# Category-conditioned linear, then top-1 routed expert feed-forward with residual

A Trainium2 kernel in Tile, and a series of changes to it. Each change is traced through the code, then its result is given.

For each of the four batches, `linear` multiplies the tokens by the category's weight matrix with seven block products (k = 1 to 7) per 512-token half, adds the bias on VectorE, and stores the result to `xc_dram` over the SP queue. Beside it, `router`, `choose` and `rank` compute logits, the winning expert, its gate and each token's rank, and scatter gate and token index into the DRAM table `slots`, which is read back as `table`. The second phase gathers the tokens of each expert, runs `first_layer` over four groups of hidden columns and then `second_layer`, again with seven products, and scatters gated rows plus the residual into `out`. PE and SP run in the order written, inside `tc.manual_schedule`, and the other engines are ordered by the scheduler through tile dependencies. PSUM banks and SBUF tiles rotate through tags with few slots, so PE and SP order decides whether a slot is freed in time.

## The reference

~~~python
import numpy as np
import jax
import jax.numpy as jnp
def _softmax(x, axis=-1):
    return jax.nn.softmax(x, axis=axis)
def _gelu(x):
    return jax.nn.gelu(x, approximate=True)
def _silu(x):
    return jax.nn.silu(x)
def _sigmoid(x):
    return jax.nn.sigmoid(x)
def _layernorm(x, axis=-1, eps=1e-05):
    m = jnp.mean(x, axis=axis, keepdims=True)
    v = jnp.var(x, axis=axis, keepdims=True)
    return (x - m) / jnp.sqrt(v + eps)
def _scatter_add(tgt, idx, src, axis=0):
    return tgt.at[idx].add(src)
def _segment_sum(src, seg, n):
    return jax.ops.segment_sum(src, seg, n)
kernel_name = 'mk_adaln_ffn_d1_seqx_r2_eb3615'
def setup_inputs(seed: int=0):
    np.random.seed(seed)
    _w = jnp.asarray
    def _rec_inputs():
        import jax
        import jax.numpy as jnp
        _rk = jax.random.key(seed)
        x = -0.0003929 + 0.9999 * jax.random.normal(jax.random.fold_in(_rk, 1), (4, 1024, 512), jnp.float32)
        _lenS = 1024 - jax.random.randint(jax.random.fold_in(_rk, 7), (4,), 0, max(1, 1024 // 4) + 1, jnp.int32)
        _lenS2 = 1024 - jax.random.randint(jax.random.fold_in(_rk, 8), (4,), 0, max(1, 1024 // 4) + 1, jnp.int32)
        itok_B_0_63 = jax.random.randint(jax.random.fold_in(_rk, 11), (4,), 0, 64, jnp.int32)
        return (x, itok_B_0_63)
    x, itok_B_0_63 = _rec_inputs()
    def _L0_cond_setup():
        import jax, jax.numpy as jnp
        import numpy as np
        NUM_CATEGORIES = 64
        INPUT_DIM = 512
        HIDDEN_DIM = 512
        B = 128
        S = 64
        key = jax.random.key(seed)
        kx, kc, kw = jax.random.split(key, 3)
        x = jax.random.normal(kx, (B, S, INPUT_DIM), dtype=jnp.float32)
        cat_ids = jax.random.randint(kc, (B,), 0, NUM_CATEGORIES, dtype=jnp.int32)
        W = 0.02 * jax.random.normal(kw, (NUM_CATEGORIES, INPUT_DIM, HIDDEN_DIM), dtype=jnp.float32)
        b = jnp.zeros((NUM_CATEGORIES, HIDDEN_DIM), dtype=jnp.float32)
        return {'x': x, 'cat_ids': cat_ids, 'W': W, 'b': b}
    _L0_cond_all = _L0_cond_setup()
    _L0_cond_in = {k: v for k, v in _L0_cond_all.items() if k in ('W', 'b')}
    del _L0_cond_all
    def _L0_ffn_setup():
        import math
        import jax, jax.numpy as jnp
        import numpy as np
        B, S, D, F, E = (8, 1024, 512, 2048, 8)
        CAPACITY_FACTOR = 1.0
        key = jax.random.key(seed)
        k1, k2, k3, k4 = jax.random.split(key, 4)
        x = jax.random.normal(k1, (B, S, D), dtype=jnp.float32)
        Wr = jax.random.normal(k2, (D, E), dtype=jnp.float32) * (1.0 / math.sqrt(D))
        W1 = jax.random.normal(k3, (E, D, F), dtype=jnp.float32) * (1.0 / math.sqrt(D))
        W2 = jax.random.normal(k4, (E, F, D), dtype=jnp.float32) * (1.0 / math.sqrt(F))
        return {'x': x, 'Wr': Wr, 'W1': W1, 'W2': W2}
    _L0_ffn_all = _L0_ffn_setup()
    _L0_ffn_in = {k: v for k, v in _L0_ffn_all.items() if k in ('Wr', 'W1', 'W2')}
    del _L0_ffn_all
    return {'x': x, 'itok_B_0_63': itok_B_0_63, 'L0_cond_W': _L0_cond_in['W'], 'L0_cond_b': _L0_cond_in['b'], 'L0_ffn_Wr': _L0_ffn_in['Wr'], 'L0_ffn_W1': _L0_ffn_in['W1'], 'L0_ffn_W2': _L0_ffn_in['W2']}
def reference(x, itok_B_0_63, L0_cond_W, L0_cond_b, L0_ffn_Wr, L0_ffn_W1, L0_ffn_W2):
    import jax
    import jax.numpy as jnp
    def _L0_cond_ref(x, cat_ids, W, b):
        import jax, jax.numpy as jnp
        import numpy as np
        NUM_CATEGORIES = 64
        INPUT_DIM = 512
        HIDDEN_DIM = 512
        B = 128
        S = 64
        selected_W = W[cat_ids]
        selected_b = b[cat_ids]
        out = jnp.einsum('bsd,bdh->bsh', x, selected_W) + selected_b[:, None, :]
        return out
    def _L0_ffn_ref(x, Wr, W1, W2):
        import math
        import jax, jax.numpy as jnp
        import numpy as np
        B, S, D, F, E = (8, 1024, 512, 2048, 8)
        CAPACITY_FACTOR = 1.0
        b, s, d = x.shape
        t = b * s
        cap = max(math.ceil(t * CAPACITY_FACTOR / E), 1)
        xf = x.reshape(t, d)
        probs = jax.nn.softmax(xf.astype(jnp.float32) @ Wr, axis=-1)
        eidx = jnp.argmax(probs, axis=-1)
        p_tok = jnp.take_along_axis(probs, eidx[:, None], axis=1)[:, 0]
        onehot = jax.nn.one_hot(eidx, E, dtype=jnp.int32)
        rank_all = jnp.cumsum(onehot, axis=0) - onehot
        rank = jnp.take_along_axis(rank_all, eidx[:, None], axis=1)[:, 0]
        keep = rank < cap
        slot = jnp.where(keep, rank, cap)
        dispatch = jnp.zeros((E, cap + 1), dtype=jnp.int32).at[eidx, slot].set(jnp.arange(t, dtype=jnp.int32))
        valid = jnp.zeros((E, cap + 1), dtype=bool).at[eidx, slot].set(keep)
        dispatch = dispatch[:, :cap]
        valid = valid[:, :cap]
        xe = xf[dispatch]
        h = jnp.maximum(jnp.einsum('ecd,edf->ecf', xe, W1), 0.0)
        ye = jnp.einsum('ecf,efd->ecd', h, W2)
        pe = p_tok[dispatch]
        ye = ye * (pe * valid.astype(ye.dtype))[:, :, None]
        y = jnp.zeros((t, d), dtype=x.dtype).at[dispatch.reshape(-1)].add(ye.reshape(E * cap, d).astype(x.dtype))
        return y.reshape(b, s, d)
    x = x + _L0_ffn_ref(_L0_cond_ref(x, itok_B_0_63, L0_cond_W, L0_cond_b), L0_ffn_Wr, L0_ffn_W1, L0_ffn_W2)
    return x
_drawn_inputs = setup_inputs
def setup_inputs(seed=0):
    import zlib
    import numpy as np
    out = dict(_drawn_inputs(seed))
    spreads = {'L0_cond_b': (0.0, 0.1)}
    factors = {}
    for name, (base, spread) in spreads.items():
        noise = np.random.default_rng([zlib.crc32(name.encode()), seed]).standard_normal(out[name].shape)
        drawn = base * np.exp(spread * noise) if base else spread * noise
        out[name] = jnp.asarray(drawn.astype(out[name].dtype))
    for name, factor in factors.items():
        out[name] = (out[name] * factor).astype(out[name].dtype)
    return out
~~~

## The kernel

This version passes the check below.

~~~python
from contextlib import ExitStack
import concourse.bass as bass
import concourse.tile as tile
from concourse import mybir
from concourse.masks import make_identity, make_upper_triangular
from concourse._compat import with_exitstack
F32 = mybir.dt.float32
I32 = mybir.dt.int32
AF = mybir.ActivationFunctionType
ALU = mybir.AluOpType
AX = mybir.AxisListType
PSUM = bass.MemoryType.PSUM
DRAM = bass.MemoryType.DRAM
P = 128
FAR = 8192.0
@with_exitstack
def kernel_body(
    ctx: ExitStack,
    tc: tile.TileContext,
    x: bass.AP,
    cat: bass.AP,
    cond_w: bass.AP,
    cond_b: bass.AP,
    wr: bass.AP,
    w1: bass.AP,
    w2: bass.AP,
    out: bass.AP,
):
    nc = tc.nc
    B, S, D = x.shape
    NCAT = cond_w.shape[0]
    E, _, F = w1.shape
    T = B * S
    CAP = -(-T // E)
    KC = D // P
    NT = T // P
    GT = S // P
    XT = 4
    CT = XT * P
    HT = CT // 2
    SC = CAP // P
    HK = KC // 2
    HC = SC // 2
    HD = D // 2
    HB = 2
    NG = F // (2 * HB * P)
    W1G = 3
    NS = E * SC
    Q = 32
    ROW = 2
    xf = x.rearrange("b s d -> (b s) d")
    of = out.rearrange("b s d -> (b s) d")
    const = ctx.enter_context(tc.tile_pool(name="const", bufs=1))
    dram = ctx.enter_context(tc.tile_pool(name="dram", bufs=1, space=DRAM))
    w1p = ctx.enter_context(tc.tile_pool(name="w1p", bufs=W1G))
    xg = ctx.enter_context(tc.tile_pool(name="xg", bufs=SC))
    def keep_warm(pool, n):
        ps = pool.tile([P, D], F32, tag="t", name="ps_idle")
        for _ in range(n):
            nc.tensor.matmul(ps, lhsT=idle[:, 0:P], rhs=idle, start=True, stop=True)
    latest = [None]
    def behind(f, *at):
        with tc.issue_after(latest[0].ins):
            f(*at)
    def unordered(group, ins):
        tc.declare_no_dep(ins.ins, group=group, reason="distinct rows")
        tc.add_to_no_dep_group(group, ins.ins)
    cat_sb = const.tile([1, B], I32, name="cat_sb")
    nc.sync.dma_start(out=cat_sb, in_=cat.unsqueeze(0))
    ident = const.tile([P, P], F32, name="ident")
    make_identity(nc, ident)
    idle = const.tile([P, D], F32, name="idle")
    nc.vector.memset(idle, 0.0)
    wr_sb = const.tile([P, KC, Q], F32, name="wr_sb")
    nc.vector.memset(wr_sb, 0.0)
    nc.scalar.dma_start(
        out=wr_sb[:, :, 0:E], in_=wr.rearrange("(kc p) e -> p kc e", p=P)
    )
    zeros = const.tile([P, T * ROW // P], F32, name="zeros")
    nc.vector.memset(zeros, 0.0)
    slots = dram.tile([T, ROW], F32, name="slots")
    nc.scalar.dma_start(out=slots.rearrange("(p s) r -> p (s r)", p=P), in_=zeros)
    before = const.tile([P, P], F32, name="before")
    make_upper_triangular(nc, before, diag=False)
    ones = const.tile([P, P], F32, name="ones")
    nc.gpsimd.memset(ones, 1.0)
    def counted(name, shape, pattern, base=0, per_partition=0):
        whole = const.tile(shape, I32, name=f"{name}_i")
        nc.gpsimd.iota(whole, pattern=pattern, base=base, channel_multiplier=per_partition)
        real = const.tile(shape, F32, name=name)
        nc.vector.tensor_copy(real, whole)
        return real
    near = counted("near", [P, NT], [[P, NT]], base=-int(FAR), per_partition=1)
    first = counted("first", [P, E], [[-1, E]], base=E)
    carry = const.tile([P, E], F32, name="carry")
    nc.vector.memset(carry, 0.0)
    wrc = [const.tile([P, KC, Q], F32, name=f"wrc_{b}") for b in range(B)]
    for t in wrc:
        nc.vector.memset(t, 0.0)
    xc_dram = [dram.tile([T, HD], F32, name=f"xc{j}_dram") for j in range(2)]
    table = const.tile([P, SC, E, ROW], F32, name="table")
    src_row = const.tile([P, NS], I32, name="src_row")
    dst_row = const.tile([P, NS], I32, name="dst_row")
    BANK = {1: "x", 2: "z", 3: "y", 4: "x", 5: "y", 6: "x", 7: "x"}
    OPENS = (1, 2, 5)
    LAST = {"x": 4, "y": 3, "z": 2}
    banks = {}
    def bank(pool, key, k, shape, name, bufs):
        tag = BANK[k]
        if k in OPENS:
            at = "_".join(str(n) for n in key)
            banks[key, tag] = pool.tile(shape, F32, tag=tag, bufs=bufs, name=f"{name}{tag}_{at}")
        return banks[key, tag]
    def sums(eng, a11, a12, a21, a22, s1, s2, s4):
        eng.tensor_tensor(s1, a21, a22, ALU.add)
        eng.tensor_tensor(a21, a11, a21, ALU.subtract)
        eng.tensor_tensor(s2, s1, a11, ALU.subtract)
        eng.tensor_tensor(s4, a12, s2, ALU.subtract)
    def differences(eng, b11, b12, b21, b22, t1, t2, t4):
        eng.tensor_tensor(t1, b12, b11, ALU.subtract)
        eng.tensor_tensor(b12, b22, b12, ALU.subtract)
        eng.tensor_tensor(t2, b22, t1, ALU.subtract)
        eng.tensor_tensor(t4, b21, t2, ALU.subtract)
    w1s, w2s = {}, {}
    def load_w1(e, g):
        t = w1p.tile([P, 7, HK, HB * P], F32, tag="w1", name=f"w1_{e}_{g}")
        for half in range(2):
            f = half * F // 2 + g * HB * P
            nc.sync.dma_start(
                out=t[:, 2 * half : 2 * half + 2, :, :].rearrange("p a k f -> p (a k) f"),
                in_=w1[e, :, f : f + HB * P].rearrange("(k p) f -> p k f", p=P),
            )
        w1s[e, g] = t
    def sum_w1(e, g):
        sums(nc.vector, *(w1s[e, g][:, k, :, :] for k in range(7)))
    with (
        tc.tile_pool(name="xin", bufs=3) as xin,
        tc.tile_pool(name="cw", bufs=2) as cwp,
        tc.tile_pool(name="wt", bufs=1) as wtp,
        tc.tile_pool(name="xt", bufs=4) as xtp,
        tc.tile_pool(name="xs", bufs=2) as xsp,
        tc.tile_pool(name="rt", bufs=2) as rt,
        tc.tile_pool(name="parts", bufs=1) as parts,
        tc.tile_pool(name="ps_l", bufs=1, space=PSUM) as ps_l,
        tc.tile_pool(name="ps_t", bufs=2, space=PSUM) as ps_t,
        tc.tile_pool(name="ps_x", bufs=1, space=PSUM) as ps_x,
    ):
        cond, xrows, xT, xS, wT, logits, routed = {}, {}, {}, {}, {}, {}, {}
        def load_batch(b):
            n = nc.sync.value_load(cat_sb[0:1, b : b + 1], min_val=0, max_val=NCAT - 1)
            w = cwp.tile([P, KC, D], F32, tag="cw", bufs=3, name=f"cw_{b}")
            nc.sync.dma_start(
                out=w,
                in_=cond_w[bass.ds(n, 1), :, :].rearrange("o (kc p) h -> p (o kc) h", p=P),
            )
            bias = cwp.tile([P, D], F32, tag="cb", bufs=3, name=f"cb_{b}")
            nc.sync.dma_start(
                out=bias, in_=cond_b[bass.ds(n, 1), :].to_broadcast([P, D])
            )
            bias_t = cwp.tile([P, KC], F32, tag="cbt", bufs=3, name=f"cbt_{b}")
            nc.sync.dma_start(
                out=bias_t, in_=cond_b[bass.ds(n, 1), :].rearrange("o (kc p) -> p (o kc)", p=P)
            )
            b11, b12, b21, b22 = (
                w[:, i * HK : (i + 1) * HK, j * HD : (j + 1) * HD]
                for i in range(2)
                for j in range(2)
            )
            wd = cwp.tile([P, 4, HK, HD], F32, tag="wd", name=f"wd_{b}")
            t1, t2, t3, t4 = (wd[:, k, :, :] for k in range(4))
            later_sums[b] = (b11, b12, b21, b22, t1, t2, t3, t4)
            cond[b] = (w, bias, bias_t, {1: b11, 2: b21, 3: b22, 4: t4, 5: t1, 6: t2, 7: t3})
        later_sums = {}
        def sum_w(b):
            b11, b12, b21, b22, t1, t2, t3, t4 = later_sums.pop(b)
            nc.vector.tensor_tensor(t1, b12, b11, ALU.subtract)
            nc.vector.tensor_tensor(t2, b22, t1, ALU.subtract)
            nc.vector.tensor_tensor(t3, b22, b12, ALU.subtract)
            nc.vector.tensor_tensor(t4, b21, t2, ALU.subtract)
        def load_x(c):
            t = xin.tile([P, XT, D], F32, tag="x", name=f"x_{c}")
            nc.sync.dma_start(
                out=t,
                in_=xf[c * CT : (c + 1) * CT, :].rearrange("(j p) d -> p j d", p=P),
            )
            xrows[c] = t
        def transpose_x(b, i):
            c, j = b * 2 + i // XT, i % XT
            if j == 0:
                xT[c] = xtp.tile([P, KC, CT], F32, tag="xT", name=f"xT_{c}")
            ps = ps_t.tile([P, KC, P], F32, tag="t", name=f"ps_xT_{c}_{j}")
            for kc in range(KC):
                nc.tensor.transpose(ps[:, kc, :], xrows[c][:, j, kc * P : (kc + 1) * P], ident)
            nc.scalar.copy(xT[c][:, :, j * P : (j + 1) * P], ps)
            if j == XT - 1:
                a11, a12, a21, a22 = (
                    xT[c][:, k * HK : (k + 1) * HK, half * HT : (half + 1) * HT]
                    for half in range(2)
                    for k in range(2)
                )
                t = xsp.tile([P, 4, HK, HT], F32, tag="xs", name=f"xs_{c}")
                s1, s2, s3, s4 = (t[:, k, :, :] for k in range(4))
                nc.vector.tensor_tensor(s1, a21, a22, ALU.add)
                nc.vector.tensor_tensor(s2, s1, a11, ALU.subtract)
                nc.vector.tensor_tensor(s3, a11, a21, ALU.subtract)
                nc.vector.tensor_tensor(s4, a12, s2, ALU.subtract)
                xS[c] = {1: a11, 2: a12, 3: s4, 4: a22, 5: s1, 6: s2, 7: s3}
        def transpose_w(b, hc):
            if hc == 0:
                wT[b] = wtp.tile([P, KC, D], F32, tag="wT", name=f"wT_{b}")
            ps = ps_t.tile([P, KC, P], F32, tag="t", name=f"ps_wT_{b}_{hc}")
            for kc in range(KC):
                nc.tensor.transpose(
                    ps[:, kc, :], cond[b][0][:, kc, hc * P : (hc + 1) * P], ident
                )
            nc.scalar.copy(wT[b][:, hc, :].rearrange("p (k n) -> p k n", n=P), ps)
        sums_of = {}
        def through(b):
            ps = ps_l.tile([P, D], F32, tag="m", name=f"ps_wr_{b}")
            for hc in range(KC):
                nc.tensor.matmul(
                    ps[hc * Q : (hc + 1) * Q, :],
                    lhsT=wr_sb[:, hc, :],
                    rhs=wT[b][:, hc, :],
                    start=True,
                    stop=True,
                )
            part = parts.tile([P, D], F32, tag="part", bufs=2, name=f"part_w_{b}")
            nc.scalar.copy(part, ps)
            ps = ps_l.tile([P, 1], F32, tag="n", name=f"ps_off_{b}")
            for hc in range(KC):
                nc.tensor.matmul(
                    ps[hc * Q : (hc + 1) * Q, :],
                    lhsT=wr_sb[:, hc, :],
                    rhs=cond[b][2][:, hc : hc + 1],
                    start=True,
                    stop=True,
                )
            off = rt.tile([P, 1], F32, tag="off", name=f"off_{b}")
            nc.vector.tensor_copy(off, ps)
            sums_of[b] = (part, off)
        def summed(into, part, name):
            n = D // P
            ps = ps_l.tile([P, n, P], F32, tag="n", name=name)
            for j in range(n):
                nc.tensor.transpose(ps[:, j, :], part[:, j * P : (j + 1) * P], ident)
            nc.vector.tensor_reduce(
                into, ps.rearrange("p j (g q) -> p j q g", q=Q)[:, :, 0:E, :], AX.X, ALU.add
            )
        def through_summed(b):
            summed(wrc[b][:, :, 0:E], sums_of[b][0], f"ps_wrT_{b}")
        def router(b, half):
            c = b * 2 + half
            ps = ps_l.tile([P, CT], F32, tag="m", name=f"ps_lT_{c}")
            for kc in range(KC):
                nc.tensor.matmul(
                    ps[kc * Q : (kc + 1) * Q, :],
                    lhsT=wrc[b][:, kc, :],
                    rhs=xT[c][:, kc, :],
                    start=True,
                    stop=True,
                )
            part = parts.tile([P, CT], F32, tag="part", bufs=2, name=f"part_{c}")
            nc.scalar.activation(part, ps, AF.Identity, bias=sums_of[b][1])
            logits[c] = part
        def router_summed(b, half):
            if half == 0:
                logits[b, "all"] = rt.tile([P, GT, E], F32, tag="lg", name=f"lg_{b}")
            lg = logits[b, "all"]
            c = b * 2 + half
            summed(lg[:, half * XT : (half + 1) * XT, :], logits.pop(c), f"ps_l_{c}")
        def over_experts(ap):
            return ap.unsqueeze(2).to_broadcast([P, GT, E])
        def choose(b):
            lg = logits.pop((b, "all"))
            top = rt.tile([P, GT], F32, tag="top", name=f"top_{b}")
            nc.vector.tensor_reduce(top, lg, AX.X, ALU.max)
            won = rt.tile([P, GT, E], F32, tag="won", name=f"won_{b}")
            nc.vector.tensor_tensor(won, lg, over_experts(top), ALU.is_equal)
            nc.vector.tensor_tensor(
                won, won, first.unsqueeze(1).to_broadcast([P, GT, E]), ALU.mult
            )
            best = rt.tile([P, GT], F32, tag="best", name=f"best_{b}")
            nc.vector.tensor_reduce(best, won, AX.X, ALU.max)
            hot = rt.tile([P, GT, E], F32, tag="hot", name=f"hot_{b}")
            nc.vector.tensor_tensor(hot, won, over_experts(best), ALU.is_equal)
            past = rt.tile([P, GT, E], F32, tag="past", name=f"past_{b}")
            nc.vector.tensor_copy(past[:, 0, :], carry)
            for j in range(1, GT):
                nc.vector.tensor_tensor(
                    past[:, j, :], past[:, j - 1, :], hot[:, j - 1, :], ALU.add
                )
            nc.vector.tensor_tensor(carry, past[:, GT - 1, :], hot[:, GT - 1, :], ALU.add)
            ex = rt.tile([P, GT, E], F32, tag="ex", name=f"ex_{b}")
            nc.vector.tensor_tensor(ex, lg, over_experts(top), ALU.subtract)
            nc.scalar.activation(ex, ex, AF.Exp)
            total = rt.tile([P, GT], F32, tag="total", name=f"total_{b}")
            nc.vector.tensor_reduce(total, ex, AX.X, ALU.add)
            row = rt.tile([P, GT, ROW], F32, tag="row", bufs=B, name=f"row_{b}")
            nc.vector.reciprocal(row[:, :, 0], total)
            nc.vector.tensor_copy(row[:, :, 1], near[:, b * GT : (b + 1) * GT])
            routed[b] = (hot, past, best, row)
        def rank(b):
            hot, past, best, row = routed.pop(b)
            rk = ps_l.tile([P, GT, E], F32, tag="n", name=f"rk_{b}")
            nc.tensor.matmul(rk, lhsT=before, rhs=hot, start=True, stop=False)
            nc.tensor.matmul(rk, lhsT=ones, rhs=past, start=False, stop=True)
            own = rt.tile([P, GT, E], F32, tag="own", name=f"own_{b}")
            nc.vector.tensor_tensor(own, rk, hot, ALU.mult)
            r = rt.tile([P, GT], F32, tag="r", name=f"r_{b}")
            nc.vector.tensor_reduce(r, own, AX.X, ALU.add)
            over = rt.tile([P, GT], F32, tag="over", name=f"over_{b}")
            nc.vector.tensor_scalar(over, r, float(CAP), FAR, ALU.is_ge, ALU.mult)
            at = rt.tile([P, GT], F32, tag="at", name=f"at_{b}")
            nc.vector.scalar_tensor_tensor(at, r, float(E), best, ALU.mult, ALU.subtract)
            dest = rt.tile([P, GT], I32, tag="dest", bufs=B, name=f"dest_{b}")
            nc.vector.scalar_tensor_tensor(dest, at, float(E), over, ALU.add, ALU.add)
            for j in range(GT):
                unordered(
                    "slots",
                    nc.gpsimd.indirect_dma_start(
                        out=slots,
                        out_offset=bass.IndirectOffsetOnAxis(ap=dest[:, j : j + 1], axis=0),
                        in_=row[:, j, :],
                        in_offset=None,
                        bounds_check=T - 1,
                        oob_is_err=False,
                    ),
                )
        def linear(b, g, k):
            key = ("lin", b, g)
            c = b * 2 + g
            if (b, g, k) == (B - 1, 1, 5):
                banks[key, "y"] = ps_l.tile([P, 2, HD], F32, tag="m", name="xcy_last")
                ps = banks[key, "y"]
            else:
                ps = bank(ps_x, key, k, [P, 2, HD], "xc", bufs=2 if BANK[k] == "x" else 1)
            _, bias, _, right = cond[b]
            for j in range(2):
                for kc in range(HK):
                    nc.tensor.matmul(
                        ps[:, j, :],
                        lhsT=xS[c][k][:, kc, j * P : (j + 1) * P],
                        rhs=right[k][:, kc, :],
                        start=(k in OPENS and j == 0 and kc == 0),
                        stop=(k == LAST[BANK[k]] and j == 1 and kc == HK - 1),
                        skip_group_check=True,
                    )
            def plus_bias(into, half):
                nc.vector.tensor_tensor(
                    into,
                    ps,
                    bias[:, half * HD : (half + 1) * HD].unsqueeze(1).to_broadcast([P, 2, HD]),
                    ALU.add,
                )
            def done(t, i, j):
                at = c * CT + i * HT
                nc.sync.dma_start(
                    out=xc_dram[j][at : at + HT, :].rearrange("(j p) d -> p j d", p=P),
                    in_=t,
                )
            if k in (1, 6, 7):
                banks[key, k] = parts.tile(
                    [P, 2, HD], F32, tag=f"s{k}", bufs=2, name=f"s{k}_{b}_{g}"
                )
                plus_bias(banks[key, k], 0 if k == 1 else 1)
            if k in (2, 3):
                t = banks.pop((key, 1 if k == 2 else 6))
                latest[0] = nc.vector.tensor_tensor(t, ps, t, ALU.add)
                done(t, 0, int(k == 3))
            if k == (7 if b < B - 1 else 5):
                t = banks.pop((key, 7))
                nc.vector.tensor_tensor(t, banks[key, "y"], t, ALU.add)
                done(t, 1, 1)
            if k == 4:
                t = parts.tile([P, 2, HD], F32, tag="c", bufs=2, name=f"xc10_{c}")
                plus_bias(t, 0)
                done(t, 1, 0)
        ORDER = (
            [(0, k) for k in (1, 2, 6, 5, 7)]
            + [(1, 1), (0, 4), (0, 3)]
            + [(1, k) for k in (6, 5, 7, 2, 4, 3)]
        )
        ORDERS = [ORDER] * (B - 1) + [
            [(g, k) for g in range(2) for k in (1, 2, 6, 7, 4)]
            + [(g, k) for k in (5, 3) for g in range(2)]
        ]
        X, WT, WM, WS = transpose_x, transpose_w, through, through_summed
        R, RS = router, router_summed
        beside = {
            (0, 0): [(sum_w, 0), (WM, 0)],
            (0, 1): [(X, 0, 4), (X, 0, 5), (WS, 0)],
            (0, 2): [(X, 0, 6), (X, 0, 7), (R, 0, 0)],
            (0, 3): [(WT, 1, 0)],
            (0, 4): [(WT, 1, 1), (RS, 0, 0)],
            (0, 5): [(WT, 1, 2), (R, 0, 1)],
            (0, 6): [(WT, 1, 3)],
            (0, 7): [(X, 1, 0), (WM, 1), (RS, 0, 1), (choose, 0)],
            (0, 8): [(X, 1, 1), (behind, sum_w, 1)],
            (0, 9): [(X, 1, 2), (WS, 1)],
            (0, 10): [(X, 1, 3)],
            (0, 11): [(X, 1, 4), (R, 1, 0)],
            (0, 12): [(X, 1, 5), (rank, 0)],
            (0, 13): [(X, 1, 6), (X, 1, 7), (RS, 1, 0)],
            (1, 0): [(R, 1, 1), (WT, 2, 0)],
            (1, 1): [(WT, 2, 1)],
            (1, 2): [(RS, 1, 1), (choose, 1), (WT, 2, 2)],
            (1, 3): [(WT, 2, 3)],
            (1, 4): [(X, 2, 0), (WM, 2)],
            (1, 5): [(X, 2, 1), (rank, 1)],
            (1, 6): [(X, 2, 2), (WS, 2)],
            (1, 7): [(X, 2, 3)],
            (1, 8): [(X, 2, 4), (R, 2, 0)],
            (1, 9): [(X, 2, 5), (behind, sum_w, 2)],
            (1, 10): [(X, 2, 6), (RS, 2, 0)],
            (1, 11): [(X, 2, 7)],
            (1, 12): [(R, 2, 1), (WT, 3, 0)],
            (1, 13): [(WT, 3, 1)],
            (2, 0): [(WT, 3, 2), (RS, 2, 1), (choose, 2)],
            (2, 1): [(X, 3, 0), (WT, 3, 3)],
            (2, 2): [(X, 3, 1), (WM, 3)],
            (2, 3): [(X, 3, 2), (rank, 2)],
            (2, 4): [(X, 3, 3), (WS, 3)],
            (2, 5): [(X, 3, 4)],
            (2, 6): [(X, 3, 5), (R, 3, 0)],
            (2, 7): [(X, 3, 6), (X, 3, 7)],
            (2, 8): [(R, 3, 1), (RS, 3, 0)],
            (2, 9): [(behind, sum_w, 3)],
            (2, 10): [(RS, 3, 1), (choose, 3)],
            (2, 11): [(behind, sum_w1, 0, 0)],
            (3, 0): [(rank, 3)],
            (3, 5): [(behind, sum_w1, 0, 1)],
            (3, 9): [(behind, sum_w1, 0, 2)],
        }
        loads = {
            (0, 0): [(load_x, 3)],
            (0, 2): [(load_x, 4)],
            (0, 11): [(load_x, 5)],
            (1, 0): [(load_batch, 3), (load_x, 6)],
            (1, 5): [(load_w1, 0, 0)],
            (1, 8): [(load_x, 7)],
            (1, 12): [(load_w1, 0, 1)],
            (2, 3): [(load_w1, 0, 2)],
        }
        with tc.manual_schedule(engines={mybir.EngineType.PE, mybir.EngineType.SP}):
            load_x(0)
            load_batch(0)
            load_x(1)
            load_batch(1)
            load_x(2)
            load_batch(2)
            keep_warm(ps_t, 6)
            for i in range(XT):
                transpose_x(0, i)
            for hc in range(KC):
                transpose_w(0, hc)
            for b in range(B):
                for i, (g, k) in enumerate(ORDERS[b]):
                    linear(b, g, k)
                    for f, *at in loads.get((b, i), []) + beside.get((b, i), []):
                        f(*at)
            keep_warm(ps_t, 2)
        nc.scalar.dma_start(
            out=table.rearrange("p c e r -> p (c e r)"),
            in_=slots.rearrange("(p s) r -> p (s r)", p=P),
        )
        token = table[:, :, :, 1].rearrange("p c e -> p e c")
        for row, *ops in ((src_row, float(T - 1), ALU.add, ALU.min), (dst_row, None, ALU.add)):
            nc.gpsimd.tensor_scalar(
                row.rearrange("p (e c) -> p e c", c=SC), token, FAR, *ops
            )
    xep = ctx.enter_context(tc.tile_pool(name="xep", bufs=1, reuse_waits="tile"))
    snap = ctx.enter_context(tc.tile_pool(name="snap", bufs=1, reuse_waits="tile"))
    xr = ctx.enter_context(tc.tile_pool(name="xr", bufs=SC, reuse_waits="tile"))
    rowp = ctx.enter_context(tc.tile_pool(name="rowp", bufs=2, reuse_waits="tile"))
    hp = ctx.enter_context(tc.tile_pool(name="hp", bufs=NG, reuse_waits="tile"))
    w2p = ctx.enter_context(tc.tile_pool(name="w2p", bufs=1, reuse_waits="tile"))
    ps_e = ctx.enter_context(tc.tile_pool(name="ps_e", bufs=2, space=PSUM, reuse_waits="tile"))
    ps_p = ctx.enter_context(tc.tile_pool(name="ps_p", bufs=2, space=PSUM, reuse_waits="tile"))
    rows, residual, xes, hs = {}, {}, {}, {}
    def load_w2(e):
        names = ("b11", "b12", "b21", "b22", "t1", "t2", "t4")
        t = {k: w2p.tile([P, NG * HB, D // 2], F32, tag=k, name=f"w2_{k}_{e}") for k in names}
        for k in ("b11", "b21", "b12", "b22"):
            i, j = int(k[1]) - 1, int(k[2]) - 1
            nc.sync.dma_start(
                out=t[k],
                in_=w2[
                    e, i * F // 2 : (i + 1) * F // 2, j * D // 2 : (j + 1) * D // 2
                ].rearrange("(m p) d -> p m d", p=P),
            )
        w2s[e] = t
    def sum_w2(e, part):
        m = slice(part * NG * HB // 2, (part + 1) * NG * HB // 2)
        names = ("b11", "b12", "b21", "b22", "t1", "t2", "t4")
        differences(nc.vector, *(w2s[e][k][:, m, :] for k in names))
    def gather(e, pool, sources, into, at):
        n = D // len(sources)
        for j, source in enumerate(sources):
            for c in range(SC):
                if j == 0:
                    into[e * SC + c] = pool.tile(
                        [P, D], F32, tag="rows", name=f"rows_{e * SC + c}"
                    )
                nc.gpsimd.indirect_dma_start(
                    out=into[e * SC + c][:, j * n : (j + 1) * n],
                    out_offset=None,
                    in_=source,
                    in_offset=bass.IndirectOffsetOnAxis(ap=at[:, c : c + 1], axis=0),
                )
    def fetch(e):
        at = rowp.tile([P, 2 * SC], I32, tag="at", name=f"at_{e}")
        n = min(2 * SC, NS - e * SC)
        nc.vector.tensor_copy(at[:, 0:n], src_row[:, e * SC : e * SC + n])
        gather(e, xr, [xf], residual, at[:, 0:SC])
        if e + 1 < E:
            gather(e + 1, xg, xc_dram, rows, at[:, SC : 2 * SC])
    def transpose_rows(e, c, parts=range(2)):
        if e not in xes:
            xes[e] = xep.tile([P, 7, HK, HC * P], F32, tag="xe", name=f"xe_{e}")
        t = xes[e]
        r = rows[e * SC + c]
        half, at = divmod(c, HC)
        n = len(parts)
        lo = parts[0] * HK
        ps = ps_e.tile([P, KC, P], F32, tag="t", name=f"ps_e_{e}_{c}_{lo}")
        for kc in range(n * HK):
            nc.tensor.transpose(ps[:, kc, :], r[:, (lo + kc) * P : (lo + kc + 1) * P], ident)
        nc.vector.tensor_copy(
            t[
                :, 2 * half + parts[0] : 2 * half + parts[0] + n, :, at * P : (at + 1) * P
            ].rearrange("p b k n -> p (b k) n"),
            ps[:, 0 : n * HK, :],
        )
        if c == SC - 1:
            b11, b21, b12, b22, t1, t2, t4 = (t[:, k, :, :] for k in range(7))
            if 0 in parts:
                nc.vector.tensor_tensor(t1, b12, b11, ALU.subtract)
            if 1 in parts:
                nc.vector.tensor_tensor(t2, b22, t1, ALU.subtract)
                nc.vector.tensor_tensor(b12, b22, b12, ALU.subtract)
                nc.vector.tensor_tensor(t4, b21, t2, ALU.subtract)
    LEFT = {1: 0, 2: 1, 3: 6, 4: 3, 5: 4, 6: 5, 7: 2}
    RIGHT1 = {1: 0, 2: 1, 3: 3, 4: 6, 5: 4, 6: 5, 7: 2}
    RIGHT2 = {1: "b11", 2: "b21", 3: "b22", 4: "t4", 5: "t1", 6: "t2", 7: "b12"}
    def first_layer(e, g, k):
        key = (1, e, g)
        ps = bank(ps_p, key, k, [P, HB, HC * P], "h", bufs=2)
        for j in range(HB):
            for kc in range(HK):
                nc.tensor.matmul(
                    ps[:, j, :],
                    lhsT=w1s[e, g][:, LEFT[k], kc, j * P : (j + 1) * P],
                    rhs=xes[e][:, RIGHT1[k], kc, :],
                    start=(k in OPENS and j == 0 and kc == 0),
                    stop=(k == LAST[BANK[k]] and j == HB - 1 and kc == HK - 1),
                    skip_group_check=True,
                )
        if k == 1:
            hs[e, g] = hp.tile([P, 7, HB, HC * P], F32, tag="h", name=f"h_{e}_{g}")
        h = hs[e, g]
        if k in (1, 6, 7):
            banks[key, k] = snap.tile(
                [P, HB, HC * P], F32, tag=f"s{k}", bufs=1 + (k == 1), name=f"s{k}_{e}_{g}"
            )
            nc.scalar.copy(banks[key, k], ps)
        def total(into, ps, part):
            latest[0] = nc.vector.tensor_tensor(into, ps, part, ALU.add)
            nc.scalar.activation(into, into, AF.Relu)
        if k == 2:
            total(h[:, 0, :, :], ps, banks.pop((key, 1)))
        if k == 7:
            total(h[:, 3, :, :], banks[key, "y"], banks.pop((key, 7)))
        if k == 4:
            nc.scalar.activation(h[:, 1, :, :], ps, AF.Relu)
        if k == 3:
            total(h[:, 2, :, :], ps, banks.pop((key, 6)))
            sums(nc.vector, *(h[:, i, :, :] for i in range(7)))
    def second_layer(e, k):
        key = (2, e)
        ps = bank(ps_p, key, k, [P, HC, HD], "y", bufs=2)
        def add(ps, half, at, part):
            n = e * SC + half * HC + at
            row = residual[n][:, part * HD : (part + 1) * HD]
            nc.vector.scalar_tensor_tensor(
                row, ps[:, at, :], table[:, half * HC + at, e, 0:1], row, ALU.mult, ALU.add
            )
        for at in range(HC):
            for m in range(NG * HB):
                nc.tensor.matmul(
                    ps[:, at, :],
                    lhsT=hs[e, m // HB][:, LEFT[k], m % HB, at * P : (at + 1) * P],
                    rhs=w2s[e][RIGHT2[k]][:, m, :],
                    start=(k in OPENS and at == 0 and m == 0),
                    stop=(k == LAST[BANK[k]] and at == HC - 1 and m == NG * HB - 1),
                    skip_group_check=True,
                )
            if k in (1, 2):
                add(ps, 0, at, 0)
            if k in (6, 3):
                add(ps, 0, at, 1)
            if k == 7:
                add(ps, 1, at, 1)
                add(banks[key, "y"], 1, at, 1)
            if k == 4:
                add(ps, 1, at, 0)
            if k in (3, 4):
                n = e * SC + (k == 4) * HC + at
                unordered(
                    "out",
                    nc.gpsimd.indirect_dma_start(
                        out=of,
                        out_offset=bass.IndirectOffsetOnAxis(ap=dst_row[:, n : n + 1], axis=0),
                        in_=residual.pop(n),
                        in_offset=None,
                        bounds_check=T - 1,
                        oob_is_err=False,
                    )
                )
    def between(e, g):
        if g > 0:
            first_layer(e, g - 1, 4)
            first_layer(e, g - 1, 3)
            ahead = e * NG + g - 1 + W1G
            if ahead < E * NG:
                load_w1(*divmod(ahead, NG))
            if ahead > W1G and ahead <= E * NG:
                behind(sum_w1, *divmod(ahead - 1, NG))
        if g >= 2:
            behind(sum_w2, e, g - 2)
        if g == 1:
            behind(fetch, e)
        if e == 0 and g > 0:
            if g == 1:
                load_w2(0)
            q = slice((g - 1) * T // (NG - 1) // P * P, g * T // (NG - 1) // P * P)
            nc.sync.dma_start(out=of[q, :], in_=xf[q, :])
    with tc.manual_schedule(engines={mybir.EngineType.PE, mybir.EngineType.SP}):
        gather(0, xg, xc_dram, rows, src_row)
        for k, part in ((1, [0]), (5, [0]), (2, [1])):
            for c in range(SC):
                transpose_rows(0, c, part)
                if (k, c) in ((1, HC - 1), (5, SC - 1), (2, HC - 1)):
                    for g in range(2):
                        first_layer(0, g, k)
        for e in range(E):
            for g in range(NG):
                if e == 0 and g < 2:
                    between(e, g)
                    first_layer(e, g, 6)
                    first_layer(e, g, 7)
                    continue
                first_layer(e, g, 1)
                first_layer(e, g, 2)
                between(e, g)
                first_layer(e, g, 6)
                first_layer(e, g, 5)
                first_layer(e, g, 7)
            second_layer(e, 1)
            first_layer(e, NG - 1, 4)
            first_layer(e, NG - 1, 3)
            if (e + 1) * NG - 1 + W1G < E * NG:
                load_w1(e + 1, W1G - 1)
            if e + 1 < E:
                behind(sum_w1, e + 1, W1G - 2)
            for c, k in enumerate((2, 6, 5, 7)):
                second_layer(e, k)
                if e + 1 < E:
                    transpose_rows(e + 1, c)
            second_layer(e, 3)
            second_layer(e, 4)
            if e + 1 < E:
                load_w2(e + 1)
_INS = ["x", "itok_B_0_63", "L0_cond_W", "L0_cond_b", "L0_ffn_Wr", "L0_ffn_W1", "L0_ffn_W2"]
_OUTS = [((4, 1024, 512), "float32")]
def kernel(**inputs):
    import numpy as _np
    import concourse.bacc as _bacc
    import concourse.tile as _tile
    from concourse import mybir as _mybir
    from concourse.bass_utils import run_bass_kernel_spmd as _run
    nc = _bacc.Bacc("TRN2", target_bir_lowering=False, num_devices=1)
    arrays, args = {}, []
    for name in _INS:
        a = _np.ascontiguousarray(inputs[name])
        arrays[f"in_{name}_dram"] = a
        args.append(
            nc.dram_tensor(
                f"in_{name}_dram", a.shape, _mybir.dt.from_np(a.dtype), kind="ExternalInput"
            ).ap()
        )
    for i, (shape, dtype) in enumerate(_OUTS):
        dt = _mybir.dt.from_np(_np.dtype(dtype))
        args.append(nc.dram_tensor(f"out_{i}_dram", shape, dt, kind="ExternalOutput").ap())
    with _tile.TileContext(nc) as tc:
        kernel_body(tc, *args)
    r = _run(nc, [arrays], core_ids=[0])
    return r.results[0]["out_0_dram"]
~~~

## The check

Each version is built for the chip and then run in the instruction-level simulator with its race detector on. The run must end, and the outputs must be finite and agree with the reference within bounds. A version can fail by a data race (a PSUM bank conflict among them), a semaphore race, a deadlock, NaN or inf, wrong values, a read of memory that it has not written, or a refusal by the build. The simulator fills memory that was never written with NaN and refuses most reads of bytes that still belong to an earlier tile. Tile gives a tile its slot at its first write; tiles of one tag take their slots in the order in which the code first writes them, while other ready work may be reordered; a deadlock over slots is found when the kernel is built.

## Change 1, to the kernel above

This one passes the check and is taken as given; a later change starts from it.

~~~diff
--- before.py
+++ after.py
@@ -560,9 +560,7 @@
             hs[e, g] = hp.tile([P, 7, HB, HC * P], F32, tag="h", name=f"h_{e}_{g}")
         h = hs[e, g]
         if k in (1, 6, 7):
-            banks[key, k] = snap.tile(
-                [P, HB, HC * P], F32, tag=f"s{k}", bufs=1 + (k == 1), name=f"s{k}_{e}_{g}"
-            )
+            banks[key, k] = snap.tile([P, HB, HC * P], F32, tag=f"s{k}", name=f"s{k}_{e}_{g}")
             nc.scalar.copy(banks[key, k], ps)
         def total(into, ps, part):
             latest[0] = nc.vector.tensor_tensor(into, ps, part, ALU.add)
~~~

## Change 2, to the kernel above

~~~diff
--- before.py
+++ after.py
@@ -361,7 +361,7 @@
                 )
             if k in (1, 6, 7):
                 banks[key, k] = parts.tile(
-                    [P, 2, HD], F32, tag=f"s{k}", bufs=2, name=f"s{k}_{b}_{g}"
+                    [P, 2, HD], F32, tag=f"s{k}", bufs=1 if k == 1 else 2, name=f"s{k}_{b}_{g}"
                 )
                 plus_bias(banks[key, k], 0 if k == 1 else 1)
             if k in (2, 3):
~~~

The `parts` tag `s1` in `linear` goes from two buffers to one, while `s6` and `s7` keep two. Two things are to be checked: whether each `s1` tile's `done` DMA sits in the SP order where no earlier load depends on the next `plus_bias`, and whether every `k == 2` sum precedes, in `ORDERS`, the next group's `k == 1` write of that tag.

In batches 0 to 2, `ORDER` puts group 0's products 1 and 2 at positions 0 and 1, and group 1's at 5 and 11; each `done` follows its sum. Ahead of a position-1 `done`, SP holds `load_x(3)`, whose slot is freed by the four transposes before the loop, and in batch 1 `load_x(5)`, `load_batch(3)` and `load_x(6)`, whose slots are freed by batch 0's work up to position 13. Ahead of a position-11 `done` stand `load_x(4)`, freed by transposes at positions 1 and 2, `load_x(7)`, freed by those at (1, 4) to (1, 7), and `load_w1` calls into three fresh slots. No load needs a later `plus_bias` into `s1`, so SP reaches every `done`.

The sum at position 1 precedes the write at 5, and the sum at 11 precedes position 0 of the next batch. Batch 3 writes at 0 and 5 and sums at 1 and 6. Each sum needs only its own `s1` tile and the `z` bank, which the previous product-2 sum freed. The waiting `plus_bias` therefore depends only on earlier work.

Verdict: it passes the check.

Result: the version passed the check.

## Change 3, on top of change 1

~~~diff
--- before.py
+++ after.py
@@ -141,6 +141,7 @@
         tc.tile_pool(name="xs", bufs=2) as xsp,
         tc.tile_pool(name="rt", bufs=2) as rt,
         tc.tile_pool(name="parts", bufs=1) as parts,
+        tc.tile_pool(name="xco", bufs=1) as xco,
         tc.tile_pool(name="ps_l", bufs=1, space=PSUM) as ps_l,
         tc.tile_pool(name="ps_t", bufs=2, space=PSUM) as ps_t,
         tc.tile_pool(name="ps_x", bufs=1, space=PSUM) as ps_x,
@@ -330,11 +331,7 @@
         def linear(b, g, k):
             key = ("lin", b, g)
             c = b * 2 + g
-            if (b, g, k) == (B - 1, 1, 5):
-                banks[key, "y"] = ps_l.tile([P, 2, HD], F32, tag="m", name="xcy_last")
-                ps = banks[key, "y"]
-            else:
-                ps = bank(ps_x, key, k, [P, 2, HD], "xc", bufs=2 if BANK[k] == "x" else 1)
+            ps = bank(ps_x, key, k, [P, 2, HD], "xc", bufs=1 if BANK[k] == "z" else 2)
             _, bias, _, right = cond[b]
             for j in range(2):
                 for kc in range(HK):
@@ -353,6 +350,8 @@
                     bias[:, half * HD : (half + 1) * HD].unsqueeze(1).to_broadcast([P, 2, HD]),
                     ALU.add,
                 )
+            def block(i, j):
+                return xco.tile([P, 2, HD], F32, tag=f"c{i}{j}", name=f"xc{i}{j}_{c}")
             def done(t, i, j):
                 at = c * CT + i * HT
                 nc.sync.dma_start(
@@ -361,19 +360,21 @@
                 )
             if k in (1, 6, 7):
                 banks[key, k] = parts.tile(
-                    [P, 2, HD], F32, tag=f"s{k}", bufs=2, name=f"s{k}_{b}_{g}"
+                    [P, 2, HD], F32, tag=f"s{k}", bufs=1 if k == 1 else 2, name=f"s{k}_{b}_{g}"
                 )
                 plus_bias(banks[key, k], 0 if k == 1 else 1)
             if k in (2, 3):
-                t = banks.pop((key, 1 if k == 2 else 6))
-                latest[0] = nc.vector.tensor_tensor(t, ps, t, ALU.add)
+                t = block(0, int(k == 3))
+                latest[0] = nc.vector.tensor_tensor(
+                    t, ps, banks.pop((key, 1 if k == 2 else 6)), ALU.add
+                )
                 done(t, 0, int(k == 3))
             if k == (7 if b < B - 1 else 5):
-                t = banks.pop((key, 7))
-                nc.vector.tensor_tensor(t, banks[key, "y"], t, ALU.add)
+                t = block(1, 1)
+                nc.vector.tensor_tensor(t, banks[key, "y"], banks.pop((key, 7)), ALU.add)
                 done(t, 1, 1)
             if k == 4:
-                t = parts.tile([P, 2, HD], F32, tag="c", bufs=2, name=f"xc10_{c}")
+                t = block(1, 0)
                 plus_bias(t, 0)
                 done(t, 1, 0)
         ORDER = (
@@ -644,9 +645,9 @@
         for e in range(E):
             for g in range(NG):
                 if e == 0 and g < 2:
-                    between(e, g)
                     first_layer(e, g, 6)
                     first_layer(e, g, 7)
+                    between(e, g)
                     continue
                 first_layer(e, g, 1)
                 first_layer(e, g, 2)
~~~

Finished `linear` blocks move to single-buffered `xco` tiles, `parts` `s1` drops to one buffer, `ps_x` `y` gets two, and `between` follows products 6 and 7 for the first two groups. Two things are to be checked: whether `ps_l`, `ps_t` and `ps_x` together fit PSUM's eight banks, and whether `s6_0_0` can be released before PE must wait on the copy into `s6_0_1`.

`ps_l` has tags `m` and `n` with one bank each, `ps_t` has two banks, and `ps_x` now takes two for `x`, two for `y` and one for `z`. That is nine against eight. For the second place, PE now runs products 6 and 7 of group 0, then 6 and 7 of group 1, and only then `first_layer(0, 0, 3)`, whose sum frees `s6_0_0`. `first_layer(0, 1, 7)` must wait until the copy into `s6_0_1` has read the `x` bank, and that copy waits for the one slot: a circle.

Both are faults, but SBUF fails earlier. In KiB per partition the pools hold: `const` 7.1, `w1p` 42, `xg` 8, `xin` 24, `cw` 46.1, `wt` 8, `xt` 32, `xs` 16, `rt` 3.8, `parts` 14, together 201. The Trainium skill's "SBUF — State Buffer" gives about 208 usable, so under 7 remain. `block` asks `xco` for four tags of `[P, 2, HD]`, 2 KiB each, so 8. `xco` is opened ahead of `ps_x`, and slots are assigned only when `TileContext` exits, so the build stops at `xco`.

Verdict: the build refuses it.

Result: the version was refused by the build.

~~~text
ValueError: Not enough space for pool "xco" with 8 kb per partition, max_allocated=0 in MemoryType.SB. There was 6.8125 kb per partition left
  Pool allocated at kernel.py:144
  line 695, in kernel: kernel_body(tc, *args)
~~~

## Change 4, to the kernel above

~~~diff
--- before.py
+++ after.py
@@ -141,6 +141,7 @@
         tc.tile_pool(name="xs", bufs=2) as xsp,
         tc.tile_pool(name="rt", bufs=2) as rt,
         tc.tile_pool(name="parts", bufs=1) as parts,
+        tc.tile_pool(name="xco", bufs=1) as xco,
         tc.tile_pool(name="ps_l", bufs=1, space=PSUM) as ps_l,
         tc.tile_pool(name="ps_t", bufs=2, space=PSUM) as ps_t,
         tc.tile_pool(name="ps_x", bufs=1, space=PSUM) as ps_x,
@@ -312,9 +313,9 @@
             over = rt.tile([P, GT], F32, tag="over", name=f"over_{b}")
             nc.vector.tensor_scalar(over, r, float(CAP), FAR, ALU.is_ge, ALU.mult)
             at = rt.tile([P, GT], F32, tag="at", name=f"at_{b}")
-            nc.vector.scalar_tensor_tensor(at, r, float(E), best, ALU.mult, ALU.subtract)
+            nc.vector.scalar_tensor_tensor(at, best, -float(CAP), r, ALU.mult, ALU.add)
             dest = rt.tile([P, GT], I32, tag="dest", bufs=B, name=f"dest_{b}")
-            nc.vector.scalar_tensor_tensor(dest, at, float(E), over, ALU.add, ALU.add)
+            nc.vector.scalar_tensor_tensor(dest, at, float(E * CAP), over, ALU.add, ALU.add)
             for j in range(GT):
                 unordered(
                     "slots",
~~~

An unused pool `xco` is opened, and `rank` computes `dest` as expert times `CAP` plus rank instead of rank times `E` plus expert. Two things are to be checked: whether tokens at or past `CAP` still get a `dest` above `T - 1`, and whether the row order written to `slots` matches the `p c e r` order in which `table` is read.

`first` is built with base `E` and step -1, so `best` holds 8 - e for expert e. The new lines give `at` = r - 512·(8 - e) and `dest` = `at` + 4096 + `over`, which is 512·e + r for a kept token. `over` is `FAR`, 8192, wherever r is at least `CAP`, 512. Such a `dest` is at least 8192, and `bounds_check=T - 1` drops it; a kept one is at most 4095. The first place holds, and the unused `xco` touches no value.

`table` is read from `slots` with "(p s) r -> p (s r)", so partition p takes rows 32p to 32p + 31, and within them `p c e r` means row 32p + 8c + e. The expert read from a row is therefore the row number modulo 8. Row 512·e + r gives r modulo 8, not e. Expert 0's token of rank 1 lands in row 1 and is read as `table[0, 0, 1]`, under expert 1. `src_row` and `dst_row` follow that layout, so each kept token whose r modulo 8 differs from e is multiplied by another expert's `w1` and `w2`, with its own gate. The output is finite and wrong.

Verdict: it gives wrong values.

Result: the version gave wrong values.

~~~text
output 0 (4, 1024, 512): relative error 9.841e-02 (under 2e-2 is asked for); farthest at (0, 790, 441): 0.452666699886322 for 1.3384326696395874
~~~
